# A change to a kernel

A Trainium2 kernel in raw Bass. Each change is traced through the code before it is run; then its result is given, and at the end why.

## The inputs

From the reference program:

~~~python
kernel_name = 'mk_macaron_d1_jaxref_r4_aebc8a'
_drawn_inputs = setup_inputs
def setup_inputs(seed: int=0):
    np.random.seed(seed)
    _w = jnp.asarray
    def _L0_attn_setup():
        import jax, jax.numpy as jnp
        import numpy as np
        NUM_HEADS = 16
        LN_EPS = 1e-05
        FEAT_EPS = 0.0001
        key = jax.random.key(seed)
        ks = jax.random.split(key, 4)
        B, L, D = (2, 512, 256)
        scale = 0.02
        return {'x': jax.random.normal(ks[0], (B, L, D), dtype=jnp.float32), 'Wqkv': jax.random.normal(ks[1], (3 * D, D), dtype=jnp.float32) * scale, 'bqkv': jnp.zeros((3 * D,), dtype=jnp.float32), 'Wout': jax.random.normal(ks[2], (D, D), dtype=jnp.float32) * scale, 'bout': jnp.zeros((D,), dtype=jnp.float32), 'gamma': jnp.ones((D,), dtype=jnp.float32), 'beta': jnp.zeros((D,), dtype=jnp.float32)}
    _L0_attn_in = _L0_attn_setup()
    def _L0_ffn_setup():
        import jax, jax.numpy as jnp
        import numpy as np
        BLOCK = 16
        _GRID = jnp.array([0.0, 0.5, 1.0, 1.5, 2.0, 3.0, 4.0, 6.0], dtype=jnp.float32)
        _MID = jnp.array([0.25, 0.75, 1.25, 1.75, 2.5, 3.5, 5.0], dtype=jnp.float32)
        def fp4_quant_dequant(x):
            shape = x.shape
            xb = x.reshape(shape[:-1] + (shape[-1] // BLOCK, BLOCK))
            scale = jnp.max(jnp.abs(xb), axis=-1, keepdims=True) / 6.0
            scale = jnp.maximum(scale, jnp.float32(1e-12))
            xn = xb / scale
            idx = jnp.searchsorted(_MID, jnp.abs(xn))
            q = _GRID[idx] * jnp.sign(xn) * scale
            return q.reshape(shape)
        def fp4_linear(x, w):
            xq = fp4_quant_dequant(x)
            wq = fp4_quant_dequant(w)
            return jnp.einsum('bsk,nk->bsn', xq, wq)
        key = jax.random.key(seed)
        k1, k2, k3, k4 = jax.random.split(key, 4)
        H, I = (256, 704)
        x = jax.random.normal(k1, (4, 1024, H), dtype=jnp.float32)
        w_gate = jax.random.normal(k2, (I, H), dtype=jnp.float32) * 0.02
        w_up = jax.random.normal(k3, (I, H), dtype=jnp.float32) * 0.02
        w_down = jax.random.normal(k4, (H, I), dtype=jnp.float32) * 0.02
        return {'x': x, 'w_gate': w_gate, 'w_up': w_up, 'w_down': w_down}
    _L0_ffn_in = _L0_ffn_setup()
    _d = {'L0_attn_x': _L0_attn_in['x'], 'L0_attn_Wqkv': _L0_attn_in['Wqkv'], 'L0_attn_bqkv': _L0_attn_in['bqkv'], 'L0_attn_Wout': _L0_attn_in['Wout'], 'L0_attn_bout': _L0_attn_in['bout'], 'L0_attn_gamma': _L0_attn_in['gamma'], 'L0_attn_beta': _L0_attn_in['beta'], 'L0_ffn_w_gate': _L0_ffn_in['w_gate'], 'L0_ffn_w_up': _L0_ffn_in['w_up'], 'L0_ffn_w_down': _L0_ffn_in['w_down']}
    _x0 = _d['L0_attn_x']
    _d['L0_attn_x'] = jax.random.normal(jax.random.fold_in(jax.random.key(seed), 1), (16, 1024, 256), dtype=_x0.dtype)
    del _x0
    return _d
def setup_inputs(seed=0):
    import zlib
    import numpy as np
    out = dict(_drawn_inputs(seed))
    spreads = {'L0_attn_bqkv': (0.0, 0.1),
     'L0_attn_bout': (0.0, 0.1),
     'L0_attn_gamma': (1.0, 0.2),
     'L0_attn_beta': (0.0, 0.1)}
    factors = {'L0_ffn_w_gate': 3.281, 'L0_ffn_w_up': 3.259, 'L0_ffn_w_down': 3.286}
    for name, (base, spread) in spreads.items():
        noise = np.random.default_rng([zlib.crc32(name.encode()), seed]).standard_normal(out[name].shape)
        drawn = base * np.exp(spread * noise) if base else spread * noise
        out[name] = jnp.asarray(drawn.astype(out[name].dtype))
    for name, factor in factors.items():
        out[name] = (out[name] * factor).astype(out[name].dtype)
    return out
~~~

## The kernel

This version passes the check below. Parts that the changes do not touch are left out, as marked.

~~~python
from contextlib import ExitStack
from dataclasses import dataclass
from typing import Callable
import math
import concourse.bass as bass
from concourse import mybir
F32 = mybir.dt.float32
F16 = mybir.dt.float16
BF16 = mybir.dt.bfloat16
I16 = mybir.dt.int16
I32 = mybir.dt.int32
ALU = mybir.AluOpType
ACT = mybir.ActivationFunctionType
AXX = mybir.AxisListType.X
RMAX = bass.bass_isa.ReduceOp.max
P = 128
D = 256
DC = D // P
INNER = 704
SUB = P // 2
BLK = 16
XB = D // BLK
HB = INNER // BLK
HEADS, E = 16, 16
# ... lines 25 to 36 left out
def blocks(ap):
    return ap.rearrange("p (b k) -> p b k", k=BLK)
def over_block(ap, n):
    return ap.unsqueeze(2).to_broadcast([ap.shape[0], n, BLK])
def column(ap, t):
    return ap[:, bass.ds(t, 1)]
def valid(t, n):
# ... lines 44 to 56 stand in the diff
    def loop_end(n_ahead, begin, turn):
        return begin + (N - n_ahead - begin) // turn * turn
# ... lines 59 to 72 stand in the diff
def macaron(nc, x, wqkv, bqkv, wout, bout, gamma, beta, wg, wu, wd, out):
    B, L, _ = x.shape
    N = B * L // P
    CH = L // P
    x_t = x.rearrange("b (c p) d -> (b c) p d", p=P)
    out_t = out.rearrange("b (c p) d -> (b c) p d", p=P)
    with ExitStack() as whole:
# ... lines 80 to 88 left out
        unscale = sbuf("unscale", [P, 4])
# ... lines 90 to 95 left out
        A = attention_constants(sbuf, N)
        area = (nc.sbuf_base + 31) // 32 * 32
        sbuf("stage_area", [P, (nc.sbuf_usable_end - nc.sbuf_base) // 4 - 16])
        def at(name, offset, shape, dt=F32):
            return nc.alloc_sbuf_tensor_at(name, shape, dt, offset=area + offset)
# ... lines 101 to 112 left out
        def _(sp):
# ... lines 114 to 122 left out
            in_order(sp, ffn_step, -5, -4)
            of_attn.load_v(sp, 4, 8)
            in_order(sp, ffn_step, -4, -3)
            of_attn.load_rows(sp)
            in_order(sp, ffn_step, -3, 1)
            in_order(sp, ffn_step, 1, 2)
            of_ffn.turn_hi(sp)
            of_ffn.turn_lo(sp)
# ... lines 131 to 137 stand in the diff
            sp.wait_ge(stored, 16 * N)
        @block.vector
        def _(dve):
            ffn_step = of_ffn_0.vector
# ... lines 142 to 159 left out
            of_attn.powers(dve)
            of_ffn.values(dve, 2)
            in_order(dve, ffn_step, 0, 1)
            of_ffn.lower(dve, 2)
# ... lines 164 to 170 stand in the diff
            ffn_step = of_ffn_0.gpsimd
            of_ffn.gpsimd(pool)
            of_attn.gpsimd(pool)
            in_order(pool, ffn_step, -6, -4)
            of_ffn.quotients(pool, 0)
            of_ffn.quotients(pool, 1)
            in_order(pool, ffn_step, -4, -1)
# ... lines 178 to 265 left out
def prepare_ffn(nc, sem, scratch, wg, wu, wd, wgu_hi, wgu_lo, wd_hi, wd_lo, unscale, ident, ident16, minus_half, eps, minus_one, offsets):
    COLS = DC * INNER
    NB = COLS // BLK
# ... lines 269 to 271 left out
    with ExitStack() as scope:
        names = ("gate", "up", "down")
        taken = 0
        def sb(shape, dt=F32):
            nonlocal taken
            cols = math.prod(shape[1:]) * (1 if dt == F32 else 0.5)
            first, taken = taken, taken + -(-int(cols) // 8) * 8
# ... lines 279 to 281 left out
        scale, inv = [[sb([P, NB]) for _ in names] for _ in range(2)]
        quarter = [sb([P, COLS], I16) for _ in names]
# ... lines 284 to 293 left out
        ps = scope.enter_context(nc.psum_tensor("ps_prep", [P, 5, 1024], F16))
# ... lines 295 to 297 left out
        step, top_ready, top_turned = sem("prep_step"), sem("prep_top"), sem("prep_top_turned")
# ... lines 299 to 354 left out
        def powers(dve, first, end):
            at = slice(first, end)
# ... lines 357 to 386 left out
        for n, dst in ((0, wgu_hi), (1, wgu_lo)):
            for w in GATE_UP:
                for a, b in ((0, RT // 2 + 1), (RT // 2 + 1, RT)):
                    src = [(hi, lo)[n][w][:, t * P:(t + 1) * P] for t in range(a, b)]
                    at = slice(w * INNER + a * SUB, w * INNER + b * SUB)
# ... lines 392 to 400 left out
        def tensor_gate_up(pe):
            for s, (w, n, src, _) in enumerate(sets):
# ... lines 403 to 410 left out
                for j, a in enumerate(src):
                    last = nc.tensor.transpose(ps[:, s % 3, j * P:(j + 1) * P], a, ident16[:])
                last.then_inc(set_turned, 1)
            drained(pe)
        def turn_hi(sp):
            sp.wait_ge(hi_ready, DOWN + 1)
            for t in range(DC):
                at = slice(t * P, (t + 1) * P)
# ... lines 419 to 452 left out
X_AHEAD = 4
W = INNER + D
def ffn_places(**first):
    places, at = {}, 45696
# ... lines 457 to 467 left out
def ffn(nc, S, T, at, N, half, x_sb, x_t, out_t, wgu_hi, wgu_lo, wd_hi, wd_lo, unscale, minus_half, eps, minus_one, offsets,
        x_loaded, attn_added, stored):
    base, round_base = half * N, half * (N + X_AHEAD)
    with ExitStack() as scope:
# ... lines 472 to 474 left out
        def pair(name, shape, dt=F32):
            return [at(f"ffn{half}_{name}{j}", place[name][j], shape, dt) for j in range(2)]
# ... lines 477 to 483 left out
        scale = pair("scale", [P, W // BLK])
        y = sb("y", [P, W])
        quarter = sb("quarter", [P, W], I16)
# ... lines 487 to 506 left out
        def ready(eng, name, t, k=1, per=1):
            eng.wait_ge(S[name], (t + base) * per + k)
        def freed(eng, name, t, bufs, per=1):
            before = t + base - bufs + 1
            if not (isinstance(before, int) and before <= 0):
                eng.wait_ge(S[name], before * per)
# ... lines 513 to 519 left out
        def round_freed(eng, name, r, bufs):
            before = r + X_AHEAD + round_base - bufs + 1
            if not (isinstance(before, int) and before <= 0):
                eng.wait_ge(S[name], before)
        def in_round(r):
            if not valid(r, N) and not valid(r + X_AHEAD, N):
                return None
            return slice(0 if valid(r, N) else INNER, W if valid(r + X_AHEAD, N) else INNER)
        def blocks_in(cols):
            return slice(cols.start // BLK, cols.stop // BLK)
        def load(sp, t):
            if not (isinstance(t, int) and t == 0):
# ... lines 532 to 538 stand in the diff
                load(sp, tl)
            if valid(tx, N):
                ready(sp, "x_split", tx)
                sp.sem_inc(S["turn"], 1)
                freed(sp, "up_done", tx, 2)
                sp.sem_inc(S["turn"], 1)
                sp.dma_start_transpose(xT[par][:], x_hl[par][:]).then_inc(S["xT" + even_odd], 16)
            if valid(th, N):
                ready(sp, "h_split", th)
                sp.sem_inc(S["turn"], 1)
                freed(sp, "down_done", th, 2)
                sp.sem_inc(S["turn"], 1)
                sp.dma_start_transpose(hT[par][:], h_hl[par][:]).then_inc(S["hT" + even_odd], 16)
            if half == 1 and valid(to, N):
# ... lines 553 to 559 stand in the diff
            if valid(th, N):
                ready(dve, "up_done", th)
                ready(dve, "silu", th)
                nc.vector.scalar_tensor_tensor(hx[par][:, 0:INNER], ps_gu[par][:, INNER:2 * INNER], unscale[:, 1:2], silu[:], ALU.mult, ALU.mult).then_inc(S["h"], 1)
            if front:
# ... lines 565 to 568 left out
                nc.vector.tensor_reduce(amax[:, blocks_in(front)], blocks(hx[par][:, front]), AXX, ALU.max, apply_absolute_value=True).then_inc(S["amax"], 1)
            if front:
# ... lines 571 to 573 left out
                at = blocks_in(front)
                nc.vector.tensor_scalar(scale[par][:, at], amax[:, at], 1.0 / (6.0 * HALF_MIN), MIN_SCALE / HALF_MIN, ALU.mult, ALU.max).then_inc(S["scale"], 1)
# ... lines 576 to 587 left out
            if back:
# ... lines 589 to 593 left out
                nc.vector.tensor_scalar(q[oth][:, back].bitcast(I16), odd[:, back].bitcast(I16), TO_CODE, TO_CODE, ALU.add, ALU.subtract).then_inc(S["q"], 1)
            if front:
                round_ready(dve, "inv", i)
                round_freed(dve, "quarter", i, 1)
                nc.vector.tensor_tensor(blocks(y[:, front]), blocks(hx[par][:, front]), over_block(inv[:, at], at.stop - at.start), ALU.mult).then_inc(S["y"], 1)
            if valid(tx, N):
                ready(dve, "x_scale_hi", tx)
                nc.vector.tensor_tensor(x_scale_lo[par][:], scale[par][:, HB:], x_scale_hi[par][:], ALU.subtract).then_inc(S["x_scale_lo"], 1)
            if valid(th - 1, N):
                ready(dve, "h_scale_hi", th - 1)
                nc.vector.scalar_tensor_tensor(h_scale_lo[oth][:], scale[oth][:, 0:HB], h_rpow2[oth][:], h_scale_hi[oth][:], ALU.mult, ALU.subtract).then_inc(S["h_scale_lo"], 1)
            if valid(th, N):
                ready(dve, "h_top", th)
                freed(dve, "h_unscale", th, 2)
                nc.vector.tensor_scalar(h_pow2[par][:].bitcast(I32), h_top[:].bitcast(I32), EXP_MASK, None, ALU.bitwise_and).then_inc(S["h_pow2"], 1)
# ... lines 609 to 615 stand in the diff
                ready(pool, "var", ts)
                freed(pool, "xn", ts, 2)
                nc.gpsimd.tensor_tensor(rstd[oth][:], var[oth][:], eps[:], ALU.add).then_inc(S["var_eps"], 1)
                ready(pool, "var_eps", ts)
                nc.gpsimd.tensor_tensor(rstd[oth][:], rstd[oth][:], minus_half[:, 0:1], ALU.pow).then_inc(S["rstd"], 1)
            if valid(ts, N):
                ready(pool, "rstd", ts)
            if valid(tx, N):
                round_ready(pool, "q", i - 2)
                ready(pool, "x_scale_lo", tx)
                turned_before(pool, "xT", tx, par)
                nc.gpsimd.tensor_tensor(blocks(x_hl[par][:, 0:D]), blocks(q[par][:, INNER:]), over_block(x_scale_hi[par][:], XB), ALU.mult)
            if valid(ts, N):
                nc.gpsimd.tensor_scalar(shift[oth][:], neg_mean[oth][:], 16.0, rstd[oth][:], ALU.mult, ALU.mult).then_inc(S["shift"], 1)
            if valid(tx, N):
                nc.gpsimd.tensor_tensor(blocks(x_hl[par][:, D:]), blocks(q[par][:, INNER:]), over_block(x_scale_lo[par][:], XB), ALU.mult).then_inc(S["x_split"], 1)
            if valid(th, N):
                round_ready(pool, "q", i - 2)
                ready(pool, "h_scale_lo", th)
# ... lines 635 to 641 stand in the diff
            if valid(tg, N):
                ready(act, "gate_done", tg)
                freed(act, "h", tg, 1)
                nc.scalar.activation(silu[:], ps_gu[par][:, 0:INNER], ACT.Silu, scale=unscale[:, 0:1]).then_inc(S["silu"], 1)
            if back:
                round_ready(act, "y", i - 1)
                round_freed(act, "odd", i - 1, 1)
                nc.scalar.activation(quarter[:, back], y[:, back], ACT.Identity, bias=offsets[:, 0:1], scale=4.0 / HALF_MIN).then_inc(S["quarter"], 1)
            if valid(tm, N):
                if half == 1 and isinstance(tm, int) and tm == 0:
                    for even_odd in ("_even", "_odd"):
                        act.wait_ge(T["xT" + even_odd], N * 8)
                if half == 0:
                    act.wait_ge(x_loaded, (tm + 1) * 16)
                else:
                    act.wait_ge(attn_added, tm + 1)
                freed(act, "shift", tm, 2)
                nc.scalar.activation(scaled_x[:], x_sb[:, tm, :], ACT.Copy, scale=-1.0 / (16.0 * D), accum_out=neg_mean[par][:]).then_inc(S["neg_mean"], 1)
            if valid(tm, N):
                ready(act, "neg_mean", tm)
                freed(act, "var_eps", tm, 2)
            if valid(ts, N):
                ready(act, "h_rpow2", ts)
                freed(act, "h_split", ts, 2)
                nc.scalar.activation(h_scale_hi[oth][:], scale[oth][:, 0:HB], ACT.Copy, scale=h_rpow2[oth][:]).then_inc(S["h_scale_hi"], 1)
                nc.scalar.activation(column(h_unscale, ts), h_pow2[oth][:], ACT.Copy, scale=unscale[:, 2:3]).then_inc(S["h_unscale"], 1)
            if valid(tm, N):
                nc.scalar.activation(squares[par][:], x_sb[:, tm, :], ACT.Square, bias=neg_mean[par][:], scale=1.0 / 16.0, accum_out=var[par][:]).then_inc(S["var"], 1)
            if valid(tn, N):
                if half == 1 and isinstance(tn, int) and tn < 2:
                    act.wait_ge(T["v_done"], N)
                    act.wait_ge(T["k_odd"], N + tn - 1)
                ready(act, "shift", tn)
                round_freed(act, "y", i + 1, 2)
            if back:
                round_ready(act, "quarter", i - 1)
                round_freed(act, "q", i - 1, 1)
                if half == 1 and isinstance(i, int) and i == 1 - X_AHEAD:
                    act.wait_ge(T["num_done"], N)
# ... lines 681 to 687 stand in the diff
                    pe.wait_ge(T["kv_first"], N)
                    pe.wait_ge(T["o_ready"], N)
                turned(pe, "xT", tg, par)
                freed(pe, "silu", tg, 2)
                freed(pe, "h", tg, 2)
                terms = [(c, wgu_hi, c % DC) for c in range(2 * DC)] + [(c, wgu_lo, c) for c in range(DC)]
                for s, (a, b) in enumerate(GU_SLICES):
                    for n, (c, w, k) in enumerate(terms):
                        last = nc.tensor.matmul(ps_gu[par][:, a:b], xT[par][:, c, :], w[:, k, a:b], start=(n == 0), stop=(n == len(terms) - 1))
                    if s == 1:
                        last.then_inc(S["gate_done"], 1)
                last.then_inc(S["up_done"], 1)
            if valid(td, N):
                if half == 1 and isinstance(td, int) and td == 0:
                    pe.wait_ge(T["z_gamma"], N)
                turned(pe, "hT", td, par)
                freed(pe, "added", td, 1)
                terms = [(c, wd_hi) for c in range(HLC)] + [(c, wd_lo) for c in range(HIC)]
                for n, (c, w) in enumerate(terms):
                    last = nc.tensor.matmul(ps_down[:, 0:D], hT[par][:, c, :], w[:, c, :], start=(n == 0), stop=(n == len(terms) - 1))
# ... lines 708 to 715 stand in the diff
QT = 3 * DC
@dataclass
class Constants:
    w_hi: object
    w_lo: object
    unscale: object
# ... lines 722 to 736 left out
def attention_constants(sbuf, N):
    def sb(name, shape, dt=F32):
        return sbuf("attn_" + name, shape, dt)
    return Constants(sb("w_hi", [P, QT + DC, DC, P], F16), sb("w_lo", [P, QT + DC, DC, P], F16), sb("unscale", [P, 2]), sb("o_scale", [P, 3]), sb("one", [P, 1]),
                     sb("rows", [P, 3, D]), sb("causal", [P, SUB]), sb("diag", [P, DC, 2 * PAIRS]), sb("even", [P, 1]), sb("odd", [P, 1]),
# ... lines 742 to 748 stand in the diff
def attention(nc, S, at, N, x_sb, A, ident, minus_half, eps, F, attn_added, set_up):
    unscale, o_scale, one, rows, causal, diag, even, odd, of_pair, of_pair_eps, eps2, own, ones3, bout3, feat_eps, keep = (
        A.unscale, A.o_scale, A.one, A.rows, A.causal, A.diag, A.even, A.odd, A.of_pair, A.of_pair_eps, A.eps2, A.own, A.ones3, A.bout3, A.feat_eps, A.keep)
    with ExitStack() as scope:
        def sb(name, shape, dt=F32):
            return at("attn_" + name, ATTN_PLACES[name], shape, dt)
        def pair(name, shape, dt=F32):
            return [at(f"attn_{name}{j}", ATTN_PLACES[name][j], shape, dt) for j in range(2)]
# ... lines 757 to 760 left out
        rstd = pair("rstd", [P, 2])
        shift = pair("shift", [P, 1])
        xn = sb("xn", [P, D])
        x_hl = pair("x_hl", [P, 2 * D], F16)
        xT = pair("xT", [P, 2 * DC, P], F16)
        expo = pair("expo", [P, 2 * DC, P])
        q_feat = pair("q_feat", [P, DC, P])
# ... lines 768 to 775 stand in the diff
        before = pair("before", [P, DC, PAIRS, VW])
        den, rden = sb("den", [P, HEADS]), sb("rden", [P, HEADS])
        o = sb("o", [P, D])
        o_hl = pair("o_hl", [P, 2 * D], F16)
        oT = pair("oT", [P, 2 * DC, P], F16)
# ... lines 781 to 784 left out
        ps_sc = psum("ps_sc", [P, 2, DC, 2, 2, SUB])
# ... lines 786 to 788 left out
        def ready(eng, name, t, k=1, per=1):
            eng.wait_ge(S[name], t * per + k)
        def freed(eng, name, t, bufs, per=1):
            before = t - bufs + 1
            if not (isinstance(before, int) and before <= 0):
                eng.wait_ge(S[name], before * per)
        def last_turned(eng, name):
# ... lines 796 to 803 stand in the diff
        def half_state(s):
            return (ps_kT_first, ps_v_second)[s][:, D:D + WIDE]
        def by_head(ap):
# ... lines 807 to 830 stand in the diff
                freed(sp, "proj_done", to, 2)
                sp.sem_inc(S["turn"], 1)
                sp.dma_start_transpose(oT[oth][:], o_hl[oth][:]).then_inc(S["oT" + even_odd], 16)
            if valid(tx, N):
                ready(sp, "x_split", tx)
                sp.sem_inc(S["turn"], 1)
# ... lines 837 to 843 stand in the diff
                if isinstance(ts, int) and ts == 0:
                    dve.wait_ge(S["consts"], CONSTS)
                dve.wait_ge(F["added"], ts + 1)
# ... lines 847 to 849 left out
            if valid(tz, N):
                ready(dve, "proj_done", tz)
                freed(dve, "z_stats", tz, 1)
                if not (isinstance(tz, int) and tz < 2):
                    dve.wait_ge(S["rstd"], tz + 5)
# ... lines 855 to 861 stand in the diff
            if valid(ts, N):
                ready(dve, "sums", ts)
            if valid(ta, N):
# ... lines 865 to 868 left out
            if valid(tz, N):
                nc.vector.bn_aggr(mv[oth][:, 2:4], z_bn6[:]).then_inc(S["z_stats"], 1)
# ... lines 871 to 876 left out
                nc.vector.scalar_tensor_tensor(by_head(before[par][:]), by_head(mid[oth][:]), column(keep, i), by_head(second[:]), ALU.mult, ALU.add).then_inc(S["before"], 1)
# ... lines 878 to 882 left out
                nc.vector.tensor_scalar(den[:].rearrange("p (g h) -> p g h", g=2), num[:, :, :, E], 4.0 * FEAT_EPS, o_scale[:, 2:3], ALU.add, ALU.mult).then_inc(S["den"], 1)
# ... lines 884 to 886 left out
            if valid(tm, N):
                ready(dve, "den", tm)
                nc.vector.reciprocal(rden[:], den[:]).then_inc(S["rden"], 1)
            if valid(tm, N):
# ... lines 891 to 894 left out
                nc.vector.tensor_tensor(o[:].rearrange("p (g h e) -> p g h e", g=2, e=E), num[:, :, :, 0:E],
                                        rden[:].rearrange("p (g h) -> p g h", g=2).unsqueeze(3).to_broadcast([P, 2, HEADS // 2, E]), ALU.mult).then_inc(S["o_ready"], 1)
            if valid(i, N) and not (isinstance(i, int) and i == N - 1):
                ready(dve, "kv_done", i)
                freed(dve, "before", i, 1)
                nc.vector.scalar_tensor_tensor(by_head(second[:]), half_state(1).rearrange("p (h w) -> p h w", w=VW), column(keep, i + 1), own_head(), ALU.mult, ALU.mult).then_inc(S["kv_second"], 1)
            if valid(i, N):
                ready(dve, "kv_done", i)
                freed(dve, "mid", i, 1)
# ... lines 904 to 917 stand in the diff
                pool.wait_ge(set_up, 5)
            if isinstance(tn, int) and tn == 0:
                pool.wait_ge(S["consts"], CONSTS)
# ... lines 921 to 923 left out
            if valid(i, N):
                ready(pool, "feat", i)
                freed(pool, "scores_done", i, 2)
                pool.sem_inc(S["turn"], 1)
                k = expo[par][:, DC:2 * DC, :].rearrange("p c (s t) -> p c s t", s=2)
                nc.gpsimd.tensor_scalar(k_eo[par][:, :, :, 0, :], k, FEAT_EPS, even[:], ALU.add, ALU.mult).then_inc(S["k_even"], 1)
                nc.gpsimd.tensor_scalar(k_eo[par][:, :, :, 1, :], k, FEAT_EPS, odd[:], ALU.add, ALU.mult).then_inc(S["k_odd"], 1)
            if valid(to, N):
                ready(pool, "o_hi", to)
                nc.gpsimd.tensor_tensor(o_hl[par][:, D:], o[:], o_hl[par][:, 0:D], ALU.subtract).then_inc(S["o_split"], 1)
# ... lines 934 to 938 left out
                nc.gpsimd.tensor_tensor(by_head(mid[oth][:]), by_head(before[oth][:]), by_head(first[:]), ALU.add).then_inc(S["mid"], 1)
# ... lines 940 to 950 left out
            if valid(tn, N) or valid(tz, N):
                nc.gpsimd.tensor_tensor(rstd[oth][:, both], mv[oth][:].rearrange("p (s two) -> p s two", two=2)[:, both, 1], eps2[:, both], ALU.add).then_inc(S["var"], 1)
                pool.wait_ge(S["var"], i + 4)
                nc.gpsimd.tensor_tensor(rstd[oth][:, both], rstd[oth][:, both], minus_half[:, both], ALU.pow).then_inc(S["rstd"], 1)
            if valid(tn, N):
                pool.wait_ge(S["rstd"], i + 4)
                pool.sem_inc(S["turn"], 1)
# ... lines 958 to 964 stand in the diff
                ready(act, "o_ready", to)
                turned_before(act, "oT", to, par)
                nc.scalar.activation(o_hl[par][:, 0:D], o[:], ACT.Copy).then_inc(S["o_hi"], 1)
            if valid(i, N):
                ready(act, "feat", i)
                freed(act, "num_done", i, 2)
                nc.scalar.activation(q_feat[par][:], expo[par][:, 0:DC, :], ACT.Identity, bias=feat_eps[:]).then_inc(S["q_feat"], 1)
                for j in range(2):
                    last = nc.scalar.activation(q_rows[par][:, :, j, :], expo[par][:, 0:DC, :], ACT.Identity, bias=of_pair_eps[:, j:j + 1], scale=of_pair[:, j:j + 1])
                last.then_inc(S["q_rows"], 1)
            if valid(tf, N):
# ... lines 976 to 978 left out
                ready(act, "qk_done", tf)
                freed(act, "q_feat", tf, 2)
                freed(act, "q_rows", tf, 2)
                freed(act, "k_odd", tf, 2)
                freed(act, "kT_done", tf, 2)
                nc.scalar.activation(expo[oth][:], ps_qk[:], ACT.Relu, bias=one[:], scale=unscale[:, 1:2]).then_inc(S["relu"], 1)
# ... lines 985 to 994 stand in the diff
                ready(act, "kT_done", i)
                freed(act, "kv_done", i, 1)
                if isinstance(i, int) and i == 0:
                    act.wait_ge(F["h_split"], N)
                nc.scalar.activation(k_nat[:], ps_kT, ACT.Identity, bias=feat_eps[:]).then_inc(S["k_nat"], 1)
            if valid(tn, N):
                ready(act, "shift", tn)
                freed(act, "x_split", tn, 1)
                nc.scalar.activation(xn[:], x_sb[:, tn, :], ACT.Identity, bias=shift[oth][:], scale=rstd[oth][:, 0:1]).then_inc(S["xn"], 1)
            if valid(tn, N):
                ready(act, "xn", tn)
                turned_before(act, "xT", tn, oth)
# ... lines 1007 to 1013 stand in the diff
                if isinstance(tf, int) and tf == 0:
                    pe.wait_ge(S["consts"], CONSTS)
                    pe.wait_ge(S["w_turned"], 64)
                    pe.wait_ge(F["h"], N)
                turned(pe, "xT", tf, oth)
                freed(pe, "feat", tf, 1)
                terms = three_terms(xT[oth])
                for col in range(2 * DC):
                    for n, (aT, w, k) in enumerate(terms):
                        last = nc.tensor.matmul(ps_qk[:, col, :], w[:, col, k], aT, start=(n == 0), stop=(n == len(terms) - 1))
                last.then_inc(S["qk_done"], 1)
            if valid(i, N):
                ready(pe, "feat", i)
                freed(pe, "kv_first", i, 1)
                for c in range(DC):
                    last = nc.tensor.transpose(ps_kT[:, c * P:(c + 1) * P], expo[par][:, DC + c, :], ident[:])
                last.then_inc(S["kT_done"], 1)
            if valid(tf, N):
                if valid(i, N):
                    ready(pe, "v_nat", i)
                    if not (isinstance(i, int) and i == 0):
                        pe.wait_ge(S["kv_second"], i)
                for n, (aT, w, k) in enumerate(terms):
                    last = nc.tensor.matmul(ps_v.rearrange("p (t m) -> p t m", t=DC), aT, w[:, 2 * DC:QT, k], start=(n == 0), stop=(n == len(terms) - 1))
                last.then_inc(S["v_done"], 1)
            if valid(tn, N):
                if isinstance(tn, int) and tn == 0:
                    pe.wait_ge(F["y"], N + X_AHEAD)
                ready(pe, "mid", tn)
# ... lines 1043 to 1049 stand in the diff
                ready(pe, "k_odd", i)
# ... lines 1051 to 1063 stand in the diff
                            last = nc.tensor.matmul(num[half(s), g, c * PAIRS:(c + 1) * PAIRS, :], q_feat[oth][half(g), c, half(s)], st[oth][half(g), c],
                                                    start=False, stop=True, skip_group_check=True)
                last.then_inc(S["num_done"], 1)
            if valid(i, N):
                for c in range(DC):
# ... lines 1069 to 1075 stand in the diff
                pe.sem_inc(S["turn"], 1)
                ready(pe, "v_nat", i + 1 if valid(tf, N) else i)
                if not valid(tf, N):
                    pe.wait_ge(S["kv_second"], N - 1)
                pe.sem_inc(S["turn"], 1)
                for c in range(DC):
# ... lines 1082 to 1088 stand in the diff
            if valid(to, N):
                if isinstance(to, int) and to == 0:
                    pe.wait_ge(F["added"], N)
                turned(pe, "oT", to, par)
                freed(pe, "z_gamma", to, 1)
                nc.tensor.matmul(ps_z[:, 0:D], ones3[:], bout3[:], start=True, stop=False)
                terms = three_terms(oT[par])
                for n, (aT, w, k) in enumerate(terms):
                    last = nc.tensor.matmul(ps_z[:, 0:D].rearrange("p (t m) -> p t m", t=DC), aT, w[:, QT:, k], start=False, stop=(n == len(terms) - 1))
                last.then_inc(S["proj_done"], 1)
        return Programs(sync_step, vector_step, gpsimd_step, scalar_step, tensor_step)
CONSTS = 14
def prepare_attention(nc, sem, S, scratch, CH, wqkv, bqkv, wout, bout, gamma, beta, ident, top, all_powers_at, A):
    unscale, o_scale, rows, diag, of_pair, eps2, bout3, keep = A.unscale, A.o_scale, A.rows, A.diag, A.of_pair, A.eps2, A.bout3, A.keep
    taken = 0
    def sb(shape, dt=F32):
        nonlocal taken
        cols = math.prod(shape[1:]) * (1 if dt == F32 else 0.5)
        first, taken = taken, taken + -(-int(cols) // 8) * 8
# ... lines 1108 to 1118 left out
    step, top_ready, scaled, split = sem("qkv_step"), sem("qkv_top"), sem("qkv_scaled"), sem("qkv_split")
# ... lines 1120 to 1141 left out
    def turn(sp, k):
# ... lines 1143 to 1145 left out
        at = slice(k // 2 * n, (k // 2 + 1) * n)
# ... lines 1147 to 1167 left out
    def masks(act):
        act.wait_ge(causal_ready, 1)
        for a in range(2):
            at = slice(a * SUB, (a + 1) * SUB)
# ... lines 1172 to 1186 left out
    def tops(dve):
# ... lines 1188 to 1192 left out
        for w, at in enumerate(parts):
            last = nc.vector.tensor_reduce(top[:, w:w + 1], raw_all[:, at], AXX, ALU.max, apply_absolute_value=True)
# ... lines 1195 to 1220 left out
        for w, at in enumerate(parts):
# ... lines 1222 to 1225 left out
        for w, at in enumerate(parts):
# ... lines 1227 to 1269 left out
~~~

## The check

Each version is built for the chip and then run in the instruction-level simulator with its race detector on. The run must end, and the outputs must be finite and agree with the reference within bounds. A version can fail by a data race, a semaphore race, a deadlock, NaN or inf, wrong values, a read of memory that it has not written, or a refusal by the build. The simulator fills memory that was never written with NaN and refuses most reads of bytes that still belong to an earlier tile.

## Change 1, to the kernel above

~~~diff
--- before.py
+++ after.py
@@ -44,13 +44,14 @@
     return not isinstance(t, int) or 0 <= t < n
 TURN = 8
 ATTN_TURN = 4
+PHASES = 4
 def in_order(eng, step, first, end):
     for i in range(first, end):
-        step(eng, i, i % 2)
+        step(eng, i, i % PHASES)
 def in_turns(eng, step, first, end, turn):
     with eng.Fori(first, end - turn + 1, turn) as i:
         for k in range(turn):
-            step(eng, i + k, (first + k) % 2)
+            step(eng, i + k, (first + k) % PHASES)
 FIRST, DEPTH = 12, 6
 def stages(eng, N, ffn_0, attn, ffn_1, ffn_ahead=6):
     first, ahead = FIRST, 4
@@ -59,14 +60,14 @@
     in_turns(eng, ffn_0, first, loop_end(ffn_ahead, first, TURN), TURN)
     in_order(eng, ffn_0, loop_end(ffn_ahead, first, TURN), N + DEPTH - 2 * ahead - 1)
     for k in range(2 * ahead + 1):
-        ffn_0(eng, N + DEPTH - 2 * ahead - 1 + k, (k + 1) % 2)
-        attn(eng, k - ahead, k % 2)
+        in_order(eng, ffn_0, N + DEPTH - 2 * ahead - 1 + k, N + DEPTH - 2 * ahead + k)
+        in_order(eng, attn, k - ahead, k - ahead + 1)
     attn_end = loop_end(ahead, ahead + 1, ATTN_TURN)
     in_turns(eng, attn, ahead + 1, attn_end, ATTN_TURN)
     in_order(eng, attn, attn_end, N + ahead - 7)
     for k in range(7):
-        attn(eng, N + ahead - 7 + k, (N + ahead - 7 + k) % 2)
-        ffn_1(eng, k - 6, k % 2)
+        in_order(eng, attn, N + ahead - 7 + k, N + ahead - 6 + k)
+        in_order(eng, ffn_1, k - 6, k - 5)
     in_order(eng, ffn_1, 1, first)
     in_turns(eng, ffn_1, first, loop_end(6, first, TURN), TURN)
     in_order(eng, ffn_1, loop_end(6, first, TURN), N + DEPTH)
@@ -131,7 +132,7 @@
             in_order(sp, ffn_step, 2, 8)
             for k in range(4):
                 of_attn.turn(sp, k)
-                ffn_step(sp, 8 + k, k % 2)
+                in_order(sp, ffn_step, 8 + k, 9 + k)
             of_ffn.drained(sp)
             of_attn.turned(sp)
             stages(sp, N, ffn_step, of_attn_steps.sync, of_ffn_1.sync, 9)
@@ -164,7 +165,7 @@
             in_order(dve, ffn_step, 1, 3)
             for k in range(9):
                 of_attn.bias(dve, k)
-                ffn_step(dve, 3 + k, (3 + k) % 2)
+                in_order(dve, ffn_step, 3 + k, 4 + k)
             stages(dve, N, ffn_step, of_attn_steps.vector, of_ffn_1.vector)
         @block.gpsimd
         def _(pool):
@@ -532,7 +533,8 @@
                 sp.wait_ge(x_loaded, t * 16)
                 sp.sem_inc(S["turn"], 1)
             sp.dma_start(x_sb[:, t, :], x_t[t]).then_inc(x_loaded, 16)
-        def sync_step(sp, i, par):
+        def sync_step(sp, i, phase):
+            par = phase % 2
             tx, th, tl, to = i + 2, i - 2, i + 9, i - 6
             even_odd = ("_even", "_odd")[par]
             if half == 0 and valid(tl, N):
@@ -553,7 +555,8 @@
                 ready(sp, "added", to)
                 sp.sem_inc(S["turn"], 1)
                 sp.dma_start(out_t[to], x_sb[:, to, :]).then_inc(stored, 16)
-        def vector_step(dve, i, par):
+        def vector_step(dve, i, phase):
+            par = phase % 2
             oth = 1 - par
             th, tx, ta = i, i + X_AHEAD, i - 4
             front, back = in_round(i), in_round(i - 1)
@@ -609,7 +612,8 @@
             if valid(th, N):
                 ready(dve, "h_pow2", th)
                 nc.vector.tensor_scalar(h_rpow2[par][:].bitcast(I32), h_pow2[par][:].bitcast(I32), -1.0, RPOW2_BITS, ALU.mult, ALU.add).then_inc(S["h_rpow2"], 1)
-        def gpsimd_step(pool, i, par):
+        def gpsimd_step(pool, i, phase):
+            par = phase % 2
             th, tx, ts = i - 2, i + 2, i + 5
             oth = 1 - par
             if valid(ts, N):
@@ -635,7 +639,8 @@
                 turned_before(pool, "hT", th, par)
                 nc.gpsimd.tensor_tensor(blocks(h_hl[par][:, 0:INNER]), blocks(q[par][:, 0:INNER]), over_block(h_scale_hi[par][:], HB), ALU.mult)
                 nc.gpsimd.tensor_tensor(blocks(h_hl[par][:, INNER:]), blocks(q[par][:, 0:INNER]), over_block(h_scale_lo[par][:], HB), ALU.mult).then_inc(S["h_split"], 1)
-        def scalar_step(act, i, par):
+        def scalar_step(act, i, phase):
+            par = phase % 2
             oth = 1 - par
             tg, ts, tm, tn = i, i - 1, i + 6, i + 5
             back = in_round(i - 1)
@@ -681,7 +686,8 @@
                 nc.scalar.activation(odd[:, back], quarter[:, back], ACT.Identity, bias=offsets[:, 1:2], scale=HALF_MIN / 4.0).then_inc(S["odd"], 1)
             if valid(tn, N):
                 nc.scalar.activation(hx[oth][:, INNER:], x_sb[:, tn, :], ACT.Identity, bias=shift[oth][:], scale=rstd[oth][:]).then_inc(S["xn"], 1)
-        def tensor_step(pe, i, par):
+        def tensor_step(pe, i, phase):
+            par = phase % 2
             tg, td = i, i - 4
             if valid(tg, N):
                 if half == 1 and isinstance(tg, int) and tg == 0:
@@ -708,8 +714,8 @@
                 last.then_inc(S["down_done"], 1)
         return Programs(sync_step, vector_step, gpsimd_step, scalar_step, tensor_step)
 ATTN_SEMS = ("sums", "stats", "var", "rstd", "shift", "xn", "x_hi", "x_split", "turn", "xT_even", "xT_odd", "qk_done", "relu", "exp", "feat", "k_even", "k_odd",
-             "q_feat", "q_rows", "v_done", "v_nat", "v_eo_even", "v_eo_odd", "kT_done", "k_nat", "scores_done", "masked", "kv_done", "kv_first", "kv_second",
-             "mid", "before", "num_done", "den", "rden", "o_ready", "o_hi", "o_split", "oT_even", "oT_odd", "proj_done",
+             "q_feat", "q_rows", "v_done", "v_nat", "kT_done", "k_nat", "scores_done", "masked", "kv_done", "kv_first", "kv_second",
+             "mid", "before", "own_done", "num_done", "den", "rden", "o_ready", "o_hi", "o_split", "oT_even", "oT_odd", "proj_done",
              "z_sums", "z_stats", "z_gamma", "x_beta", "consts", "w_turned")
 PAIRS = P // (2 * E)
 VW = E + 1
@@ -742,7 +748,7 @@
                      sb("of_pair", [P, 2]), sb("of_pair_eps", [P, 2]), sb("eps2", [P, 2]), sb("own", [P, DC, PAIRS]), sb("ones3", [P, P], BF16), sb("bout3", [P, D], BF16),
                      sb("feat_eps", [P, 1]), sb("keep", [P, N]))
 ATTN_PLACES = {"o": 8352, "oT": (1024, 2048), "o_hl": (9376, 4096), "mid": (5632, 6176), "before": (6720, 7264), "first": 7808, "second": 11264, "k_nat": 12352, "zg": 13376,
-               "k_eo": (15104, 17152), "scores": 19200, "v_nat": (23296, 24384), "v_eo": (25472, 27648), "q_feat": (29824, 30848), "q_rows": (31872, 33920),
+               "k_eo": (15104, 17152), "scores": 19200, "v_nat": (23296, 24384, 27648, 28736), "q_feat": (29824, 30848), "q_rows": (31872, 33920),
                "expo": (35968, 38016), "xT": (40064, 41088), "x_hl": (42112, 43136), "xn": 44160,
                "bn6": 45184, "z_bn6": 45216, "mv": (45248, 45280), "rstd": (45376, 45408), "shift": (45440, 45472),
                "den": 45568, "rden": 45632}
@@ -768,8 +774,7 @@
         q_rows = pair("q_rows", [P, DC, 2, P])
         k_eo = pair("k_eo", [P, DC, 2, 2, SUB])
         k_nat = sb("k_nat", [P, D])
-        v_nat = pair("v_nat", [P, 2, HEADS // 2, VW])
-        v_eo = pair("v_eo", [P, 2, 2, HEADS // 2, VW])
+        v_nat = [at(f"attn_v_nat{j}", ATTN_PLACES["v_nat"][j], [P, 2, HEADS // 2, VW]) for j in range(PHASES)]
         scores = sb("scores", [P, 2, DC, 2, 2, SUB])
         first, second = sb("first", [P, DC, PAIRS, VW]), sb("second", [P, DC, PAIRS, VW])
         mid = pair("mid", [P, DC, PAIRS, VW])
@@ -796,8 +801,6 @@
             eng.wait_ge(F[name], N * 8)
         def half(s):
             return slice(s * SUB, (s + 1) * SUB)
-        def quarter(u):
-            return slice(u * SUB // 2, (u + 1) * SUB // 2)
         ps_kT, ps_v = ps_kT_first[:, 0:D], ps_v_second[:, 0:D]
         WIDE = DC * PAIRS * VW
         num = ps_num[:, :, 0:WIDE].rearrange("p g (h w) -> p g h w", w=VW)
@@ -807,24 +810,15 @@
             return ap.rearrange("p c k w -> p (c k) w")
         def own_head():
             return own[:].rearrange("p c k -> p (c k)").unsqueeze(2).to_broadcast([P, DC * PAIRS, VW])
-        def placed(eng, t, par):
-            eng.wait_ge(S[("v_eo_even", "v_eo_odd")[par]], (t - par) * 32 + 64)
         def turned(eng, name, t, par):
             eng.wait_ge(S[name + ("_even", "_odd")[par]], (t - par) * 8 + 16)
         def turned_before(eng, name, t, par):
             if not (isinstance(t, int) and t < 2):
                 turned(eng, name, t - 2, par)
-        def sync_step(sp, i, par):
-            tx, tv, to, oth = i + 3, i + 1, i - 1, 1 - par
+        def sync_step(sp, i, phase):
+            par = phase % 2
+            tx, to, oth = i + 3, i - 1, 1 - par
             even_odd = ("_even", "_odd")[oth]
-            if valid(tv, N):
-                ready(sp, "v_nat", tv)
-                sp.sem_inc(S["turn"], 1)
-                freed(sp, "num_done", tv, 2)
-                sp.sem_inc(S["turn"], 1)
-                for s in range(2):
-                    for a in range(2):
-                        sp.dma_start(v_eo[oth][half(a), s, a], v_nat[oth][half(s), a]).then_inc(S["v_eo" + even_odd], 16)
             if valid(to, N):
                 ready(sp, "o_split", to)
                 sp.sem_inc(S["turn"], 1)
@@ -837,7 +831,8 @@
                 freed(sp, "v_done", tx, 2)
                 sp.sem_inc(S["turn"], 1)
                 sp.dma_start_transpose(xT[oth][:], x_hl[oth][:]).then_inc(S["xT" + even_odd], 16)
-        def vector_step(dve, i, par):
+        def vector_step(dve, i, phase):
+            par = phase % 2
             oth = 1 - par
             ts, tf, tm, tz, ta = i + 4, i + 1, i - 1, i - 3, i - 4
             if valid(ts, N):
@@ -855,7 +850,7 @@
                 nc.vector.bn_stats(z_bn6[:], ps_z[:, 0:D]).then_inc(S["z_sums"], 1)
             if valid(tm, N):
                 ready(dve, "scores_done", tm)
-                nc.vector.tensor_tensor(scores[:].rearrange("p g c s j q -> p (g c s j) q"), ps_sc[:].rearrange("p g c s j q -> p (g c s j) q"),
+                nc.vector.tensor_tensor(scores[:].rearrange("p g c a j q -> p (g c a j) q"), ps_sc[:].rearrange("p g c a j q -> p (g c a j) q"),
                                         causal[:].unsqueeze(1).to_broadcast([P, 4 * PAIRS, SUB]), ALU.mult).then_inc(S["masked"], 1)
             if valid(tz, N):
                 ready(dve, "z_sums", tz)
@@ -904,14 +899,14 @@
                 if isinstance(i, int) and i == 0:
                     last_turned(dve, "hT_even")
                 nc.vector.tensor_tensor(by_head(first[:]), half_state(0).rearrange("p (h w) -> p h w", w=VW), own_head(), ALU.mult).then_inc(S["kv_first"], 1)
-        def gpsimd_step(pool, i, par):
+        def gpsimd_step(pool, i, phase):
+            par = phase % 2
             oth = 1 - par
             tn, tx, tm, to, tb, tz = i + 3, i + 2, i - 1, i - 2, i - 3, i - 3
             if isinstance(i, int) and i == -1:
                 pool.wait_ge(F["q"], N + X_AHEAD)
-                for j in range(2):
+                for j in range(PHASES):
                     nc.gpsimd.memset(v_nat[j][:], 1.0).then_inc(set_up, 1)
-                    nc.gpsimd.memset(v_eo[j][:], 0.0).then_inc(set_up, 1)
             if isinstance(i, int) and i == 1:
                 last_turned(pool, "hT_even")
                 nc.gpsimd.memset(before[0][:], 0.0).then_inc(set_up, 1)
@@ -958,7 +953,8 @@
                 nc.gpsimd.tensor_scalar(shift[oth][:], mv[oth][:, 0:1], -1.0, rstd[oth][:, 0:1], ALU.mult, ALU.mult).then_inc(S["shift"], 1)
             if valid(tb, N):
                 nc.gpsimd.tensor_tensor(x_sb[:, tb, :], x_sb[:, tb, :], rows[:, 2, :], ALU.add).then_inc(S["x_beta"], 1)
-        def scalar_step(act, i, par):
+        def scalar_step(act, i, phase):
+            par = phase % 2
             oth = 1 - par
             tn, tf, to = i + 3, i + 1, i - 2
             if valid(to, N):
@@ -985,10 +981,7 @@
                 if isinstance(tf, int) and tf == 0:
                     act.wait_ge(set_up, 4)
                 ready(act, "v_done", tf)
-                freed(act, "kv_done", tf, 2)
-                if not (isinstance(tf, int) and tf < 2):
-                    placed(act, tf - 2, oth)
-                nc.scalar.activation(v_nat[oth][:].rearrange("p a j w -> p (a j) w")[:, :, 0:E], blocks(ps_v), ACT.Copy, scale=unscale[:, 0:1]).then_inc(S["v_nat"], 1)
+                nc.scalar.activation(v_nat[(phase + 1) % PHASES][:].rearrange("p a j w -> p (a j) w")[:, :, 0:E], blocks(ps_v), ACT.Copy, scale=unscale[:, 0:1]).then_inc(S["v_nat"], 1)
                 ready(act, "relu", tf)
                 nc.scalar.activation(expo[oth][:], expo[oth][:], ACT.Exp, scale=-1.0).then_inc(S["exp"], 1)
             if valid(i, N):
@@ -1007,7 +1000,8 @@
                 nc.scalar.activation(x_hl[oth][:, 0:D - 1], xn[:, 0:D - 1], ACT.Copy).then_inc(S["x_hi"], 1)
         def three_terms(aT):
             return [(aT[:, c], w, c % DC) for c, w in [(c, A.w_hi) for c in range(2 * DC)] + [(c, A.w_lo) for c in range(DC)]]
-        def tensor_step(pe, i, par):
+        def tensor_step(pe, i, phase):
+            par = phase % 2
             oth = 1 - par
             tf, tn, to = i + 1, i - 1, i - 2
             if valid(tf, N):
@@ -1043,7 +1037,6 @@
                 if not (isinstance(tn, int) and tn == 0):
                     pe.wait_ge(S["before"], tn)
                 ready(pe, "q_feat", tn)
-                placed(pe, tn, oth)
                 ready(pe, "masked", tn)
                 freed(pe, "o_ready", tn, 1)
             if valid(i, N):
@@ -1051,13 +1044,17 @@
                 ready(pe, "q_rows", i)
                 freed(pe, "masked", i, 1)
             if valid(tn, N):
+                pe.sem_inc(S["turn"], 1)
                 for c in range(DC):
-                    for r in range(PAIRS):
-                        for u in range(4):
-                            s, m = u // 2, u % 2
-                            h = c * PAIRS + r % 2 * 2
-                            nc.tensor.matmul(num[quarter(u), r // 2, h:h + 2, :], scores[:, r // 2, c, s, r % 2, quarter(m)], v_eo[oth][:, s, :, c * PAIRS + r, :],
-                                             start=(c == 0 and r % 2 == 0), stop=False, skip_group_check=True)
+                    for g in range(2):
+                        for h in range(PAIRS):
+                            j, a = h // 2, h % 2
+                            for s in range(2):
+                                last = nc.tensor.matmul(num[half(s), g, c * PAIRS + h, :], scores[half(s), g, c, a, j, :], v_nat[(phase - 1) % PHASES][half(s), a, c * PAIRS + g * 2 + j, :],
+                                                        start=(c == 0 and h == 0), stop=False, skip_group_check=True)
+                last.then_inc(S["own_done"], 1)
+                ready(pe, "own_done", tn)
+                pe.sem_inc(S["turn"], 1)
                 for c in range(DC):
                     for s, st in enumerate((before, mid)):
                         for g in range(2):
@@ -1069,7 +1066,7 @@
                     for s in range(2):
                         for a in range(2):
                             for g in range(2):
-                                last = nc.tensor.matmul(ps_sc[half(a), g, c, s], k_eo[par][half(g), c, s, a], q_rows[par][half(g), c, :, half(s)], start=True, stop=True)
+                                last = nc.tensor.matmul(ps_sc[half(s), g, c, a], k_eo[par][half(g), c, s, a], q_rows[par][half(g), c, :, half(s)], start=True, stop=True)
                 last.then_inc(S["scores_done"], 1)
             if valid(i, N):
                 ready(pe, "k_nat", i)
@@ -1082,7 +1079,7 @@
                     for g in range(2):
                         for s in range(2):
                             j = c * PAIRS + g * 2
-                            own_v = v_nat[par][half(s), :, j:j + 2, :].rearrange("p a j w -> p j a w")
+                            own_v = v_nat[phase][half(s), :, j:j + 2, :].rearrange("p a j w -> p j a w")
                             last = nc.tensor.matmul(half_state(s)[half(g), c * PAIRS * VW:(c + 1) * PAIRS * VW].rearrange("p (j a w) -> p j a w", a=2, w=VW),
                                                     k_nat[half(s), c * P + g * SUB:c * P + (g + 1) * SUB], own_v, start=True, stop=True)
                 last.then_inc(S["kv_done"], 1)
~~~

### Trace

1. Hunks in order.
- `in_order`, `in_turns`, `stages` and the one-step calls in the sync and vector blocks now pass `i % PHASES` (4) instead of a parity.
- All FFN steps take `phase` and derive `par = phase % 2`.
- `ATTN_SEMS` drops `v_eo_even` and `v_eo_odd` and adds `own_done`.
- `ATTN_PLACES` drops `v_eo` and gives `v_nat` four places: 23296, 24384, 27648, 28736.
- `quarter`, `placed` and the four v_eo DMAs of the attention `sync_step` go.
- Pool's set-up memsets become four of v_nat.
- The v_nat write on ScalarE uses slot `(phase + 1) % PHASES` and loses `freed(act, "kv_done", tf, 2)` and `placed`.
- On TensorE the own-block product reads v_nat with K=64, a wait on `own_done` follows, scores land at `half(s)` with index `a`, and kv reads `v_nat[phase]`.

2. Is the phase consistent between loops and straight code? N = 16·1024/128 = 128. In the attention loop first = 5 and `loop_end(4, 5, 4)` = 5 + 119//4·4 = 121. Trips begin at 5, 9, ..., 117, all congruent to 1 mod 4, and `(first + k) % PHASES` gives 1, 2, 3, 0. `in_order` resumes at 121, whose phase is 1. FFN loops start at 12 with turn 8, so phases also hold. Negative steps: -4 % 4 = 0 and -1 % 4 = 3. Old parities such as `(k + 1) % 2` for step 125 + k equal the new phase mod 2. `8 + k` and `3 + k` agree as well. Closed by `TURN = 8` and `ATTN_TURN = 4`, both multiples of four.

3. Do the four slots fit? A v_nat tile is 2·8·17·4 = 1088 bytes. Slots are 23296–24384, 24384–25472, 27648–28736 and 28736–29824. `q_feat` begins at 29824 and the old second v_eo was exactly 27648–29824. No overlap.

4. Does the set-up count still work? Pool at i = -1 issues four memsets, each incrementing `set_up` once. ScalarE's `act.wait_ge(set_up, 4)` at tf = 0 therefore means all four slots are filled, including the ones column. The memset of `before[0]` is still the fifth, which matches `pool.wait_ge(set_up, 5)`. The bytes are a subset of those the old memsets wrote, behind the same `pool.wait_ge(F["q"], N + X_AHEAD)`.

5. Is each slot read by the right token? The step for i writes tf = i+1 into (phase+1)%4. kv reads token i from `phase`. The own product reads tn = i-1 from (phase-1)%4. For i = 0: write slot 1, kv slot 0, no own product. For i = 5: write 6 into slot 2, kv slot 1, own token 4 in slot 0. For i = 128: own token 127 in slot 3. Write-before-read: at step tn the kv matmuls waited for `v_nat` of i+1 (or of i at the end), so token tn was complete a step earlier.

6. With `freed` and `placed` removed, can ScalarE overwrite a slot still in use? Token 8 goes into slot 0, last held by token 4. Its readers are kv at step 4 and own at step 5. ScalarE waits `ready(act, "v_done", tf)`, value 9, from the matmul of step 7. Before that TensorE passed `ready(pe, "own_done", tn)` for tn = 4 at step 5. Matmuls also complete in program order, as the Trainium skill's TensorE page states. The removed waits are superseded.

7. Is the algebra of the own product the same? Old output head was `c*PAIRS + r % 2 * 2` plus a, group r//2, value pair c·4 + r. With r = 2g + j and h = 2j + a, the new code uses head c·4 + h, `scores[half(s), g, c, a, j, :]` and `v_nat[half(s), a, c*4 + 2g + j]`. Since old v_eo[half(a), s, a] was v_nat[half(s), a], the sums agree. `ps_sc[half(s), g, c, a]` receives [64, 2, 64] from `q_rows[..., :, half(s)]`. All 128 partitions and all 16 rows of 64 are written before the mask reads them. The printed head of `masks` builds `causal` per half with `for a in range(2)`; its body is left out. In the old layout both halves held 64 keys against 64 queries, so each half needed the same triangle.

8. Are accumulation bits right? For each g, c = 0 and h = 0 issues `start` for s = 0 and then s = 1, on partitions 0–63 and 64–127. By the skill's PSUM page a start clears only the bank on the quadrants written, so the second spares the first. The other columns find clear bits and overwrite. The before/mid matmuls use `start=False` and accumulate. The old code likewise issued starts on successive quadrants.

9. Do row tiles collide? `ps_sc` is 4096 bytes: g selects the 2 KiB bank and row tile half(g) feeds bank g, as before. In the own product, row tile half(s) writes bank g on partitions half(s). Both row tiles thus reach one bank, in disjoint quadrants. The PSUM page quotes a guide that forbids row tiles sharing a bank at once, yet its measured error is for one bank and quadrant; here the quadrants never meet. The next group, row half(g) to `num[half(s), g]`, does meet: g = 0, s = 1 goes from rows 0–63 to partitions 64–127, just written by rows 64–127. That crossing is closed by the wait on `own_done`, whose increment sits on the last own matmul. Earlier num writes are done because of `freed(pe, "o_ready", tn, 1)`. This same-bank point stays as a residual doubt.

10. Can the new wait hang? `own_done` rises once per tn, and the wait asks for tn + 1 right after that matmul is issued. tn runs 0 to 127 without gaps, so it is met. The `turn` increments have no printed waiter.

11. Is `scores` safe? VectorE writes token tm after `scores_done` of tm, issued after own of tm-1 in the same step. Closed by TensorE order and the `own_done` wait.

12. Does FFN 1 overwrite v_nat too early? FFN placement lines are left out. The last readers of slots 2 and 3 are own of 126 and 127 and kv of 126 and 127. All precede `num_done` = 128, the event old v_eo[1] readers ended with. Slots 0 and 1 now end earlier than the old kv reads. No wait printed in FFN 1 names a removed semaphore.

13. Are operands legal? Own operands start together at partition 0 or 64 and the output starts there too, M = 64, N = 17, F32, inside one bank.

14. Weighing: no definite fault appears. The riskiest new access is the own product's write of bank g from two row tiles, followed by the differently tiled accumulation. The second part is closed by `ready(pe, "own_done", tn)`, the first by disjoint quadrants. The forecast is a pass; should it fail, a PSUM bank conflict is the likeliest form.

Verdict before the run: it passes the check (chance of passing: 77 in 100).

### Result

The version passed the check. It also gave the right result on a Trainium2 chip.

## Why change 1 passed

A near version failed with a data race:

~~~text
PsumBankConflict: PSUM bank conflict (core 0): PE WRITE(attn_ps_num) and the earlier PE WRITE(attn_ps_num) both use PSUM bank 6, partitions 0-31, and nothing orders them: the earlier instruction is PE instruction #4660 and engine PE is only synchronized with PE instructions through #4597. PSUM collision: two Tensor Engine matmuls from different row tiles (stationary operands at SBUF partitions 0 and 64, tiling mode 64x64) write the same PSUM bank quadrant (partitions 0-63 and 0-63) without ordering. The PE array runs different row tiles of one tiling mode concurrently; on trn2 this is NRT error 1004 (PSUM_COLLISION) at 4 or more fp32 columns per matmul and silently wrong sums at 1-2 columns. [cut]
~~~

From that version to this one:

~~~diff
--- before.py
+++ after.py
@@ -716,5 +716,5 @@
 ATTN_SEMS = ("sums", "stats", "var", "rstd", "shift", "xn", "x_hi", "x_split", "turn", "xT_even", "xT_odd", "qk_done", "relu", "exp", "feat", "k_even", "k_odd",
              "q_feat", "q_rows", "v_done", "v_nat", "kT_done", "k_nat", "scores_done", "masked", "kv_done", "kv_first", "kv_second",
-             "mid", "before", "num_done", "den", "rden", "o_ready", "o_hi", "o_split", "oT_even", "oT_odd", "proj_done",
+             "mid", "before", "own_done", "num_done", "den", "rden", "o_ready", "o_hi", "o_split", "oT_even", "oT_odd", "proj_done",
              "z_sums", "z_stats", "z_gamma", "x_beta", "consts", "w_turned")
 PAIRS = P // (2 * E)
@@ -1045,4 +1045,5 @@
                 freed(pe, "masked", i, 1)
             if valid(tn, N):
+                pe.sem_inc(S["turn"], 1)
                 for c in range(DC):
                     for g in range(2):
@@ -1050,6 +1051,9 @@
                             j, a = h // 2, h % 2
                             for s in range(2):
-                                nc.tensor.matmul(num[half(s), g, c * PAIRS + h, :], scores[half(s), g, c, a, j, :], v_nat[(phase - 1) % PHASES][half(s), a, c * PAIRS + g * 2 + j, :],
-                                                 start=(c == 0 and h == 0), stop=False, skip_group_check=True)
+                                last = nc.tensor.matmul(num[half(s), g, c * PAIRS + h, :], scores[half(s), g, c, a, j, :], v_nat[(phase - 1) % PHASES][half(s), a, c * PAIRS + g * 2 + j, :],
+                                                        start=(c == 0 and h == 0), stop=False, skip_group_check=True)
+                last.then_inc(S["own_done"], 1)
+                ready(pe, "own_done", tn)
+                pe.sem_inc(S["turn"], 1)
                 for c in range(DC):
                     for s, st in enumerate((before, mid)):
~~~

The change could most easily have broken in TensorE's writes to `num`. The own product now contracts 64 rows, so `scores[half(s), ...]` sits on row tile `half(s)` and writes `num[half(s), g]`. The state product that follows takes `q_feat[oth][half(g), c, half(s)]`, so row tile `half(g)` writes the same region. At s = 0, g = 1, rows 64–127 write partitions 0–63, which the own product wrote from rows 0–63. At s = 1, g = 0 it is the reverse.

The deciding rule comes from the message and the PSUM page: two TensorE writes from different row tiles of one tiling mode into one bank × quadrant collide unless ordered. Queue order is not enough. `last.then_inc(S["own_done"], 1)` with `ready(pe, "own_done", tn)` supplies the order.

The near version lacked that pair. Its message gives bases 0 and 64, mode 64x64 and partitions 0-63 for both writes, which fits s = 0, g = 1 (likely; it does not name the slices).

Before change 1, the own product contracted all 128 rows with 32-partition outputs, so it was not a different row tile of the same mode.

The guide quoted on the PSUM page forbids different row tiles to access one bank at the same time; the message speaks of the bank quadrant.

The trace in hindsight. The forecast was right. Step 9 decided it: it found that the state product's row tiles cross into quadrants just written by the other row tile, and closed that with the wait on `own_done`. It named the g = 0, s = 1 crossing; the near message's partitions fit its mirror, g = 1, s = 0, which the code issues earlier and the same wait covers. The pass in the simulator and the right result on the chip settle step 9's residual doubt about row tiles sharing a bank in disjoint quadrants, for this kernel. Step 12 rested partly on left-out FFN placement lines, and step 7 on the left-out body of `masks`; both said so.

To carry over. When a matmul's contraction shrinks to half the array, list the row tile, bank and quadrants of each neighbouring PSUM write, and look for a completion wait on TensorE wherever different row tiles of one tiling mode meet in a bank quadrant.
